# A change to a kernel

A Trainium2 kernel in raw Bass. Each change is traced through the code before it is run; then its result is given, and at the end why.

## The inputs

From the reference program:

~~~python
kernel_name = 'mk_conv_seq_d1_conv_nchw64_c0af1e'
_drawn_inputs = setup_inputs
def setup_inputs(seed: int = 0):
    np.random.seed(seed)
    _w = jnp.asarray
    def _rec_inputs():
        import jax
        import jax.numpy as jnp
        _gk = jax.random.key(seed)
        x = -0.000125 + 0.9999 * jax.random.normal(jax.random.fold_in(_gk, 1), (2, 64, 512, 512), jnp.float32)
        return x
    x = _rec_inputs()
    def _L0_conv_setup():
        import jax, jax.numpy as jnp
        import numpy as np
        from jax import lax
        _REC_LO = np.array([0.23037781330885523, 0.7148465705525415, 0.6308807679295904, -0.02798376941698385, -0.18703481171888114, 0.030841381835986965, 0.032883011666982945, -0.010597401784997278], dtype=np.float32)
        _DEC_LO = _REC_LO[::-1].copy()
        _DEC_HI = (_REC_LO * np.array([-1.0, 1.0] * 4, dtype=np.float32)).copy()
        _FLEN = 8
        _K = 0.1
        _LN_EPS = 1e-05
        def _dwt_last(x):
            pad = [(0, 0)] * (x.ndim - 1) + [(_FLEN - 1, _FLEN - 1)]
            xe = jnp.pad(x, pad, mode='symmetric')[..., 1:]
            L = xe.shape[-1]
            lhs = xe.reshape(-1, 1, L)
            rhs = jnp.stack([jnp.asarray(_DEC_LO[::-1]), jnp.asarray(_DEC_HI[::-1])])[:, None, :]
            y = lax.conv_general_dilated(lhs, rhs, window_strides=(2,), padding='VALID')
            y = y.reshape(x.shape[:-1] + (2, y.shape[-1]))
            return (y[..., 0, :], y[..., 1, :])
        def _dwt_axis(x, axis):
            x = jnp.swapaxes(x, axis, -1)
            a, d = _dwt_last(x)
            return (jnp.swapaxes(a, axis, -1), jnp.swapaxes(d, axis, -1))
        key = jax.random.key(seed)
        k1, k2, k3 = jax.random.split(key, 3)
        B, C, H, W = (2, 64, 512, 512)
        x = jax.random.normal(k1, (B, C, H, W), dtype=jnp.float32)
        conv_w = jax.random.normal(k2, (C, C), dtype=jnp.float32) * (1.0 / np.sqrt(C))
        conv_b = jax.random.normal(k3, (C,), dtype=jnp.float32) * 0.01
        ln_w = jnp.ones((C,), dtype=jnp.float32)
        ln_b = jnp.zeros((C,), dtype=jnp.float32)
        return {'x': x, 'conv_w': conv_w, 'conv_b': conv_b, 'ln_w': ln_w, 'ln_b': ln_b}
    _L0_conv_all = _L0_conv_setup()
    _L0_conv_in = {k: v for k, v in _L0_conv_all.items() if k in ('conv_w', 'conv_b', 'ln_w', 'ln_b', )}
    del _L0_conv_all
    return {
        "x": x,
        "L0_conv_conv_w": _L0_conv_in["conv_w"],
        "L0_conv_conv_b": _L0_conv_in["conv_b"],
        "L0_conv_ln_w": _L0_conv_in["ln_w"],
        "L0_conv_ln_b": _L0_conv_in["ln_b"],
    }
def setup_inputs(seed=0):
    import zlib
    import numpy as np
    out = dict(_drawn_inputs(seed))
    spreads = {'L0_conv_ln_w': (1.0, 0.2), 'L0_conv_ln_b': (0.0, 0.1)}
    factors = {'L0_conv_conv_b': 5.937}
    for name, (base, spread) in spreads.items():
        noise = np.random.default_rng([zlib.crc32(name.encode()), seed]).standard_normal(out[name].shape)
        drawn = base * np.exp(spread * noise) if base else spread * noise
        out[name] = jnp.asarray(drawn.astype(out[name].dtype))
    for name, factor in factors.items():
        out[name] = (out[name] * factor).astype(out[name].dtype)
    return out
~~~

## The kernel

This version passes the check below. Parts that the changes do not touch are left out, as marked.

~~~python
from contextlib import ExitStack
import concourse.bass as bass
from concourse import mybir
import numpy as np
F32 = mybir.dt.float32
F32R = mybir.dt.float32r
ALU = mybir.AluOpType
ACT = mybir.ActivationFunctionType
AX = mybir.AxisListType
B, C, H, W = 2, 64, 512, 512
P = 128
NIMG = B * C
TAPS = 8
L = (H + TAPS - 1) // 2
NB = H // P
BW = P // 2 + 3
HB = 64
QW = HB // 2 + 3
HALF = P + 3
MAIN = 2 * P
TAIL = L - MAIN
TIMG = 16
TROWS = 6
TP = TROWS * TIMG
TGROUP = 64
NTAIL = NIMG // TGROUP
LAGS = 9
K_GATE = 0.1
LN_EPS = 1e-5
GATE_ONE = 1.0 + 1e-8 / K_GATE ** 2
MB = 88
MPAD = L + 2
SEG = [(0, 172), (172, 170), (342, 170)]
SEGLOW = [0, 86, L - MB]
PAIRS = L + 1
RG = 4
TPS = B * RG
STEPS = PAIRS // RG
TRIPS = STEPS // 2
WCOLS = 2 * RG
VB = 4
LOW = P // VB // 2
M_LAG = 2
Z_LAG = 5
LAG = TPS + 6
# ... lines 46 to 64 left out
    last = np.zeros((P, TP), np.float32)
# ... lines 66 to 73 left out
    up = np.zeros((MB, W), np.float32)
# ... lines 75 to 81 left out
def first_row(pair):
    return (8097 * pair - 2000) // 4096
# ... lines 84 to 95 left out
def tile_row(pair):
    return 0 if pair == 0 else H - 2 if pair == PAIRS - 1 else first_row(pair)
# ... lines 98 to 102 left out
        for at in (0, LOW):
            mean[p, v, at + 2 * v + p // C] = 1.0 / C
    for t in range(TPS):
        for at in (0, LOW):
# ... lines 107 to 109 left out
def build(nc, x, conv_wt, conv_b, ln_w, ln_b, c_bands, c_up, c_rows, c_mean, c_spread, c_low, out):
    m_dram = nc.dram_tensor("m_scratch", (NIMG, MPAD, L), F32, kind="Internal").ap()
# ... lines 112 to 116 left out
    with ExitStack() as ctx:
        def sb(name, shape, dt=F32):
            return ctx.enter_context(nc.sbuf_tensor(name, shape, dt))
        def sem(name):
            return ctx.enter_context(nc.semaphore(name))
# ... lines 122 to 143 left out
        rec = sb("rec", [P, 2, 4, HALF])
        resid = sb("resid", [P, 4, HALF])
        scaled = sb("scaled", [P, 2, 2, HALF])
        x_rows = sb("x_rows", [P, 2, B, RG // 2, 2, W])
# ... lines 148 to 155 left out
        def part(tensor, rows, at, shape):
            dims = [chr(ord("a") + i) for i in range(len(tensor.shape) - 1)]
            flat = tensor[:].rearrange(f"p {' '.join(dims)} -> p ({' '.join(dims)})")
            n = int(np.prod(shape))
            to = [chr(ord("a") + i) for i in range(len(shape))]
            ap = flat[0:rows, at:at + n].rearrange(f"p ({' '.join(to)}) -> p {' '.join(to)}",
                                                   **dict(zip(to[:-1], shape[:-1])))
            return ap, at + n
        x_in, _ = part(y, P, 0, (2, NB, W))
        hfilt, _ = part(x_rows, P, 2 * TPS * W - 2 * NB * 2 * MAIN, (2, NB, 2, MAIN))
        spread_in, _ = part(x_rows, P, 0, (TPS, P))
        sq, _ = part(y_sq, P, 0, (2, 2, 2, HALF))
        sd, at = part(z, P, 0, (2, 2, 2, 2, HALF))
        energy, at = part(z, P, at, (4, HALF))
        logd, at = part(z, P, at, (4, HALF))
        x_last, _ = part(z, TP, at, (NIMG // TIMG, W))
# ... lines 172 to 179 left out
        banks = ctx.enter_context(nc.psum_tensor("banks", [P, 8, 512], F32))
# ... lines 181 to 186 left out
        ready = sem("ready")
        x_landed = [sem(f"x_landed{i}") for i in range(2)]
        m_stored = [sem(f"m_stored{i}") for i in range(2)]
        tail_in = sem("tail_in")
        tail_stored = sem("tail_stored")
        first_done = sem("first_done")
        upper_done = [sem(f"upper_done{j}") for j in range(4)]
        unit_open = sem("unit_open")
        h_done = sem("h_done")
        h_copied = [sem(f"h_copied{q}") for q in range(NB)]
        w_done = sem("w_done")
        sd_done = [sem(f"sd_done{k}") for k in range(2)]
        folded = sem("folded")
        sq_done = sem("sq_done")
        energy_done = sem("energy_done")
        log_done = sem("log_done")
        rec_done = sem("rec_done")
        resid_done = sem("resid_done")
        scaled_done = sem("scaled_done")
        m_done = sem("m_done")
# ... lines 207 to 228 left out
        NCONST = 10
        WREADY = 1
        block = ctx.enter_context(nc.Block())
        def h_bank(q):
            return banks[:, q, :].rearrange("p (f n) -> p f n", f=2)
        def w_bank(v):
            return banks[:, 4 + v, 0:2 * HALF].rearrange("p (s n) -> p s n", s=2)
        def w_banks(blk):
            return banks[:, 4 + 2 * blk:6 + 2 * blk, 0:2 * HALF].rearrange("p h (s n) -> p h s n", s=2)
        def q_bank(t):
            return banks[0:MB, t % 2, 0:3 * P].rearrange("p (s m) -> p s m", s=3)
        def y_bank(t):
            return banks[:, 2 + t % 4, :]
# ... lines 242 to 246 left out
        def _(sp):
            def load_image(i, u):
                sp.dma_start(x_in[:, u], x_img[i]).then_inc(x_landed[u], 16)
# ... lines 250 to 256 left out
            for col, src in ((b_col, conv_b), (lnw_col, ln_w), (lnb_col, ln_b)):
                sp.dma_start(col[:], bass.AP(src.tensor, 0, [[0, 2], [1, C], [1, 1]])).then_inc(const_in, 16)
            sp.dma_start(b_rows[:], bass.AP(conv_b.tensor, 0, [[0, P], [1, C]])).then_inc(const_in, 16)
            sp.wait_ge(cleared, 1)
            sp.dma_start(m_dram[:, 0, :], zero_row[:]).then_inc(pads_out, 16)
            sp.dma_start(m_dram[:, MPAD - 1, :], zero_row[:]).then_inc(pads_out, 16)
            load_image(1, 1)
            sp.dma_start(tail_band[:], c_bands[0:TP, nb + ns:]).then_inc(tail_in, 16)
            for r in range(TROWS):
                sp.dma_start(x_last[r * TIMG:(r + 1) * TIMG], x_tail[:, :, H - TROWS + r, :]).then_inc(tail_in, 16)
            def store_m(i2, u):
                sp.wait_ge(m_done, 4 * i2 + 2 * u + 2)
                sp.dma_start(m_dram[2 * i2 + u, 1:1 + MAIN, :].rearrange("(k p) n -> p k n", p=P),
                             m_out[:, u]).then_inc(m_stored[u], 16)
            def images(p, store=True):
                for u in range(2):
                    sp.wait_ge(h_done, 8 * p + NB * u - NB)
                    load_image(2 * p + u, u)
                    if store:
                        store_m(p - M_LAG, u)
            for p in range(1, M_LAG):
                images(p, store=False)
            with sp.Fori(M_LAG, NIMG // 2) as p:
                images(p)
            def load_x(step, u, t):
                b, r = t // RG, t % RG
                pair = RG * step + r
                low = tile_row(pair) if isinstance(step, int) else first_row(pair)
                if not (isinstance(step, int) and step < 2):
                    sp.wait_ge(y_done, TPS * step - 2 * TPS + t + 1)
                sp.dma_start(x_rows[r % 2 * C:(r % 2 + 1) * C, u, b, r // 2],
                             x[b, :, bass.ds(low, 2), :]).then_inc(xr_landed[u][b], 16)
            def load_m(step, u, b):
                if not (isinstance(step, int) and step < 2):
                    sp.wait_ge(q_done, TPS * step - 2 * TPS + RG * b + RG)
                for s in range(2):
                    src = m_dram[b * C:(b + 1) * C, bass.ds(RG * step + s, RG), :]
                    sp.dma_start(m_rows[s * C:(s + 1) * C, u, b], src).then_inc(mr_landed[u][b], 16)
            for t in range(RG):
                load_x(0, 0, t)
            sp.wait_ge(pads_out, 32)
            for u in range(2):
                sp.wait_ge(m_stored[u], 16 * (C // 2))
            for u in range(2):
                load_m(u, u, 0)
            for i2 in range(NIMG // 2 - M_LAG, NIMG // 2 - 1):
                for u in range(2):
                    store_m(i2, u)
            for t in range(RG, TPS):
                load_x(0, 0, t)
            sp.wait_ge(w_done, 4 * (NIMG + NTAIL))
            for t in range(TPS):
                load_x(1, 1, t)
            for u in range(2):
                store_m(NIMG // 2 - 1, u)
            for u in range(2):
                sp.wait_ge(m_stored[u], 16 * (NIMG // 2))
            for u in range(2):
                load_m(u, u, 1)
            def step(n, u):
                for t in range(TPS):
                    if t % RG == 0:
                        load_m(n, u, t // RG)
                    load_x(n, u, t)
# ... lines 321 to 354 left out
            def step(n, u):
                for j in range(TPS):
                    store_z(n, u, j)
# ... lines 358 to 368 left out
        def _(pe):
            def h_ready(i2, u, q):
                if q == 0:
                    pe.wait_ge(x_landed[u], 16 * i2 + 16)
                if not (isinstance(i2, int) and 2 * i2 + u == 0):
                    for c in (q, q + 1):
                        pe.wait_ge(h_copied[c], 2 * i2 + u)
            def w_ready(i2, u, blk):
                if not (isinstance(i2, int) and 2 * i2 + u == 0):
                    pe.wait_ge(sd_done[blk], 2 * i2 + u)
            def h_part(u, r, q, k):
                rows, at = slice(HB * r, HB * r + HB), HB // 2 * r
                n = min(QW, MAIN - HB * k - at)
                for c in range(2):
                    last = nc.tensor.matmul(h_bank(q)[HB * c:HB * c + HB, :, HB * k + at:HB * k + at + n],
                                            x_in[rows, u, k, P * q + HB * c:P * q + HB * c + HB],
                                            bands[rows, k, :, at:at + n], start=(r == 0 and k == 0),
                                            stop=(r == 1 and k == NB - 1), skip_group_check=True)
                return last
            def w_part(u, r, v, k):
                rows, at = slice(HB * r, HB * r + HB), HB // 2 * r
                blk, q, f = v // 2, 2 * (v % 2) + k // 2, k % 2
                for c in range(2):
                    last = nc.tensor.matmul(w_bank(v)[HB * c:HB * c + HB, :, HB * (k // 2) + at:HB * (k // 2) + at + QW],
                                            hfilt[rows, u, q, 1 - f, P * blk + HB * c:P * blk + HB * c + HB],
                                            sums[rows, q, f, :, at:at + QW], start=(r == 0 and k == 0),
                                            stop=(r == 1 and k == 3), skip_group_check=True)
                return last
            def upper(i2, u, n):
                n2, v, unit, k = i2 + u, 1 - u, n // 4, n % 4
                if n % 8 == 0:
                    if unit < NB:
                        h_ready(n2, v, unit)
                    else:
                        w_ready(i2, u, unit // 2 - 2)
                    pe.sem_inc(unit_open, 1)
                last = h_part(v, 0, unit, k) if unit < NB else w_part(u, 0, unit - NB, k)
                if n % 8 == 7:
                    last.then_inc(first_done if isinstance(i2, int) and i2 < 0 else upper_done[n // 8], 1)
            def lower(i2, u, n):
                v, unit, k = 1 - u, n // 4, n % 4
                if n % 8 == 0:
                    if isinstance(i2, int) and i2 < 0:
                        pe.wait_ge(first_done, n // 8 + 1)
                    elif isinstance(i2, int) and i2 == NIMG // 2 - 1 and u == 1:
                        pe.wait_ge(upper_done[n // 8], NIMG)
                    else:
                        pe.wait_ge(upper_done[n // 8], 2 * i2 + u + 1)
                    pe.sem_inc(unit_open, 1)
                last = h_part(v, 1, unit, k) if unit < NB else w_part(u, 1, unit - NB, k)
                if k == 3:
                    last.then_inc(h_done if unit < NB else w_done, 1)
            def step(i2, u, first=False, after=True):
                for n in range(8 * NB):
                    if after or n >= 4 * NB:
                        upper(i2, u, n)
                    if n < LAGS and not first:
                        lower(i2 - 1 + u, 1 - u, 8 * NB - LAGS + n)
                    elif n >= LAGS and (after or n >= 4 * NB + LAGS):
                        lower(i2, u, n - LAGS)
            pe.wait_ge(bands_in, 16)
            for n in range(4 * NB):
                upper(-1, 1, n)
                if n >= LAGS:
                    lower(-1, 1, n - LAGS)
            for n in range(4 * NB - LAGS, 4 * NB):
                lower(-1, 1, n)
            pe.wait_ge(sums_in, 16)
            step(0, 0, first=True)
            step(0, 1)
            with pe.Fori(1, NIMG // 2 - 1) as p:
                step(p, 0)
                step(p, 1)
            step(NIMG // 2 - 1, 0)
            step(NIMG // 2 - 1, 1, after=False)
            for n in range(LAGS):
                lower(NIMG // 2 - 1, 1, 8 * NB - LAGS + n)
            def h_tail(i):
                for q in range(NB):
                    pe.wait_ge(h_copied[q], NIMG + i)
                    for j in range(TGROUP // TIMG):
                        o = banks[:, q, 0:TGROUP // TIMG * TP].rearrange("p (f k n j i) -> p f k n j i", f=2, k=2, n=TAIL, j=2)
# ... lines 451 to 502 left out
            def up(p, k):
                o = y_bank(k)
                pe.wait_ge(q_copied, 2 * TPS * p + k + 1)
                for s, (w0, n) in enumerate(SEG):
                    for part in (q_hi, q_lo):
                        last = nc.tensor.matmul(o[:, w0:w0 + n], part[:, k % 2, s, :], up_w[:, w0:w0 + n],
                                                start=False, stop=(s == 2 and part is q_lo), skip_group_check=True)
                last.then_inc(y_done, 1)
# ... lines 511 to 528 left out
            def trip(p, first=False, last=False):
                tiles = TPS if last else 2 * TPS
                for k in range(tiles):
# ... lines 532 to 539 left out
                    if not (first and k < LAG):
                        spread(p, k - LAG, first)
                    up(p, k)
            pe.wait_ge(ready, WREADY)
            for bank_user in (*h_copied, *sd_done):
                pe.wait_ge(bank_user, NIMG + NTAIL)
            conv_m(0, 0)
            trip(0, first=True)
# ... lines 548 to 554 left out
        def _(act):
            nc.scalar.preload_act_table_set("natural_log_exp_and_others")
            act.wait_ge(cleared, 1)
            def copy_h(i2, u, q, n=2 * MAIN):
                act.wait_ge(h_done, 8 * i2 + NB * u + q + 1)
                if q == 1 and not (isinstance(i2, int) and i2 == 0):
                    act.wait_ge(w_done, 8 * i2 + 4 * u - 4)
                nc.scalar.copy(hfilt[:, u, q].rearrange("p f n -> p (f n)")[:, 0:n], banks[:, q, 0:n]).then_inc(h_copied[q], 1)
            def copy_sd(i2, u, blk):
                act.wait_ge(w_done, 8 * i2 + 4 * u + 2 * blk + 2)
                if blk == 0 and not (isinstance(i2, int) and i2 == 0):
                    act.wait_ge(scaled_done, 2 * i2 + u - 1)
                nc.scalar.copy(sd[:, u, blk].rearrange("p h s n -> p h (s n)"),
                               banks[:, 4 + 2 * blk:6 + 2 * blk, 0:2 * HALF]).then_inc(sd_done[blk], 1)
            def squares(i2, u):
                act.wait_ge(folded, 2 * i2 + u + 1)
                if not (isinstance(i2, int) and 2 * i2 + u == 0):
                    act.wait_ge(energy_done, 2 * i2 + u)
                nc.scalar.activation(sq, sd[:, u], ACT.Square, scale=0.5 ** 0.5 / K_GATE).then_inc(sq_done, 1)
            def log(i2, u):
                act.wait_ge(energy_done, 2 * i2 + u + 1)
                if not (isinstance(i2, int) and 2 * i2 + u == 0):
                    act.wait_ge(rec_done, 2 * i2 + u)
                nc.scalar.activation(logd, energy, ACT.Ln, bias=gate_one[:]).then_inc(log_done, 1)
            def exp(i2, u):
                act.wait_ge(log_done, 2 * i2 + u + 1)
                if not (isinstance(i2, int) and i2 == 0):
                    act.wait_ge(m_done, 4 * i2 + 2 * u - 2)
                nc.scalar.activation(rec[:, u], logd, ACT.Exp, scale=-1.0).then_inc(rec_done, 1)
            def step(i2, u, before=True, after=True):
                n2, b2, v = i2 + u, i2 - 1 + u, 1 - u
                if before:
                    copy_sd(b2, v, 1)
                if after:
                    copy_h(n2, v, 1)
                if before:
                    squares(b2, v)
                if after:
                    copy_h(n2, v, 3)
                if before:
                    log(b2, v)
                copy_sd(i2, u, 0)
                if before:
                    exp(b2, v)
            for q in (1, 3):
                copy_h(0, 0, q)
            step(0, 0, before=False)
            step(0, 1)
            with act.Fori(1, NIMG // 2 - 1) as p:
                step(p, 0)
                step(p, 1)
            step(NIMG // 2 - 1, 0)
            step(NIMG // 2 - 1, 1, after=False)
            copy_sd(NIMG // 2 - 1, 1, 1)
            for i in range(NTAIL):
                for q in (1, 3):
                    copy_h(NIMG // 2, i, q, TGROUP // TIMG * TP)
            squares(NIMG // 2 - 1, 1)
            log(NIMG // 2 - 1, 1)
            exp(NIMG // 2 - 1, 1)
            for i in range(NTAIL):
                for blk in range(2):
                    copy_sd(NIMG // 2, i, blk)
                squares(NIMG // 2, i)
                log(NIMG // 2, i)
                exp(NIMG // 2, i)
            def copy_q(p, k):
                act.wait_ge(q_done, 2 * TPS * p + k + 1)
                if not (isinstance(p, int) and p == 0 and k < 2):
                    act.wait_ge(y_done, 2 * TPS * p + k - 1)
                nc.scalar.copy(q_hi[:, k % 2], q_bank(k)).then_inc(qhi_done, 1)
            def square_y(p, k):
# ... lines 627 to 662 left out
        def _(dve):
            nc.vector.memset(gate_one[:], GATE_ONE)
            nc.vector.memset(ln_eps[:], LN_EPS)
            nc.vector.memset(zero_row[:], 0.0).then_inc(cleared, 1)
            def copy_h(i2, u, q, n=2 * MAIN):
                dve.wait_ge(h_done, 8 * i2 + NB * u + q + 1)
                if q == 0 and not (isinstance(i2, int) and i2 == 0):
                    dve.wait_ge(w_done, 8 * i2 + 4 * u - 4)
                nc.vector.tensor_copy(hfilt[:, u, q].rearrange("p f n -> p (f n)")[:, 0:n], banks[:, q, 0:n]
                                      ).then_inc(h_copied[q], 1)
            def fold(i2, u):
                for done in sd_done:
                    dve.wait_ge(done, 2 * i2 + u + 1)
                nc.vector.tensor_tensor(sd[:, u, :, 1, :, 0:HALF - P], sd[:, u, :, 0, :, P:HALF],
                                        sd[:, u, :, 1, :, 0:HALF - P], ALU.add).then_inc(folded, 1)
            def energies(i2, u):
                dve.wait_ge(sq_done, 2 * i2 + u + 1)
                if not (isinstance(i2, int) and 2 * i2 + u == 0):
                    dve.wait_ge(resid_done, 2 * i2 + u)
                parts = sq.rearrange("p k h s n -> p (k h) s n")
                nc.vector.tensor_tensor(energy, parts[:, :, 0], parts[:, :, 1], ALU.add).then_inc(energy_done, 1)
            def gate(i2, u, part):
                n = 2 * i2 + u + 1
                if part == 0:
                    dve.wait_ge(rec_done, n)
                    nc.vector.scalar_tensor_tensor(resid[:], energy, GATE_ONE, rec[:, u],
                                                   ALU.add, ALU.mult).then_inc(resid_done, 1)
                if part == 1:
                    dve.wait_ge(resid_done, n)
                    nc.vector.scalar_tensor_tensor(scaled[:].rearrange("p k h n -> p (k h) n"), resid[:], -2.0,
                                                   sd[:, u].rearrange("p k h s n -> p (k h) s n")[:, :, 0],
                                                   ALU.add, ALU.mult).then_inc(scaled_done, 1)
                if part == 2:
                    dve.wait_ge(scaled_done, n)
                    if isinstance(i2, int) and i2 >= NIMG // 2:
                        dve.wait_ge(m_stored[u], 16 * (NIMG // 2))
                    elif not (isinstance(i2, int) and i2 == 0):
                        dve.wait_ge(m_stored[u], 16 * i2)
                    r = rec[:, u].rearrange("p (k h) n -> p k h n", k=2)
                    nc.vector.tensor_tensor(m_out[:, u, :, 0:P], scaled[:, :, 0, 0:P], r[:, :, 0, 0:P], ALU.mult
                                            ).then_inc(m_done, 1)
                    nc.vector.tensor_tensor(m_out[:, u, :, P:L], scaled[:, :, 1], r[:, :, 1], ALU.mult
                                            ).then_inc(m_done, 1)
            def step(i2, u, before=True, after=True):
                n2, b2, v = i2 + u, i2 - 1 + u, 1 - u
                two_before = not (isinstance(i2, int) and 2 * i2 + u < 2)
                if before:
                    fold(b2, v)
                if two_before:
                    gate(i2 - 1, u, 0)
                    gate(i2 - 1, u, 1)
                if after:
                    copy_h(n2, v, 0)
                if two_before:
                    gate(i2 - 1, u, 2)
                if after:
                    copy_h(n2, v, 2)
                if before:
                    energies(b2, v)
# ... lines 722 to 733 left out
            dve.wait_ge(dve_chain, 2)
            nc.vector.tensor_tensor(b_scaled[:], b_cent[:], lnw_col[:], ALU.mult).then_inc(ready, 1)
            step(0, 0, before=False)
            step(0, 1)
            with dve.Fori(1, NIMG // 2 - 1) as p:
                step(p, 0)
                step(p, 1)
            step(NIMG // 2 - 1, 0)
            step(NIMG // 2 - 1, 1, after=False)
            fold(NIMG // 2 - 1, 1)
            for part in range(3):
                gate(NIMG // 2 - 1, 0, part)
            for i in range(NTAIL):
                for q in (0, 2):
                    copy_h(NIMG // 2, i, q, TGROUP // TIMG * TP)
            energies(NIMG // 2 - 1, 1)
            for part in range(3):
                gate(NIMG // 2 - 1, 1, part)
            for i in range(NTAIL):
                fold(NIMG // 2, i)
                energies(NIMG // 2, i)
                for part in range(3):
                    gate(NIMG // 2, i, part)
            def row_weights_of(p, u, first=False):
                if not first:
                    dve.wait_ge(q_done, 2 * TPS * p + TPS * u - TPS)
                f = rows_f[:, bass.ds((2 * p + u) * WCOLS, WCOLS)]
                nc.vector.tensor_tensor(w_rows[:, u], f.unsqueeze(2).to_broadcast([P, WCOLS, C]),
                                        w_cent[:].unsqueeze(1).to_broadcast([P, WCOLS, C]),
                                        ALU.mult).then_inc(wr_done, 1)
# ... lines 764 to 858 left out
_INS = ['x', 'L0_conv_conv_w', 'L0_conv_conv_b', 'L0_conv_ln_w', 'L0_conv_ln_b']
_OUTS = [((B, C, H, W), 'float32')]
def kernel(**inputs):
# ... lines 862 to 872 left out
    for name, a in given:
        a = _np.ascontiguousarray(a)
        arrays[f"in_{name}_dram"] = a
        args.append(nc.dram_tensor(f"in_{name}_dram", a.shape, _mybir.dt.from_np(a.dtype), kind="ExternalInput").ap())
    for i, (shape, dtype) in enumerate(_OUTS):
        dt = _mybir.dt.from_np(_np.dtype(dtype))
        args.append(nc.dram_tensor(f"out_{i}_dram", shape, dt, kind="ExternalOutput").ap())
# ... lines 880 to 884 left out
~~~

## The check

Each version is built for the chip and then run in the instruction-level simulator with its race detector on. The run must end, and the outputs must be finite and agree with the reference within bounds. A version can fail by a data race, a semaphore race, a deadlock, NaN or inf, wrong values, a read of memory that it has not written, or a refusal by the build. The simulator fills memory that was never written with NaN and refuses most reads of bytes that still belong to an earlier tile.

## Change 1, to the kernel above

~~~diff
--- before.py
+++ after.py
@@ -40,7 +40,8 @@
 WCOLS = 2 * RG
 VB = 4
 LOW = P // VB // 2
-M_LAG = 2
+XB = 4
+M_LAG = 2 * XB
 Z_LAG = 5
 LAG = TPS + 6
 def filter_bands():
@@ -161,14 +162,14 @@
             ap = flat[0:rows, at:at + n].rearrange(f"p ({' '.join(to)}) -> p {' '.join(to)}",
                                                    **dict(zip(to[:-1], shape[:-1])))
             return ap, at + n
-        x_in, _ = part(y, P, 0, (2, NB, W))
+        x_in, _ = part(y, P, 0, (XB, NB, W))
         hfilt, _ = part(x_rows, P, 2 * TPS * W - 2 * NB * 2 * MAIN, (2, NB, 2, MAIN))
         spread_in, _ = part(x_rows, P, 0, (TPS, P))
         sq, _ = part(y_sq, P, 0, (2, 2, 2, HALF))
-        sd, at = part(z, P, 0, (2, 2, 2, 2, HALF))
+        sd, at = part(z, P, 0, (XB, 2, 2, 2, HALF))
         energy, at = part(z, P, at, (4, HALF))
         logd, at = part(z, P, at, (4, HALF))
-        x_last, _ = part(z, TP, at, (NIMG // TIMG, W))
+        x_last, _ = part(x_rows, TP, 0, (NIMG // TIMG, W))
         var = sb("var", [P, W])
         lvar = sb("lvar", [P, W])
         r_try = sb("r_try", [P, W])
@@ -185,7 +186,7 @@
         pads_out = sem("pads_out")
         dve_chain = sem("dve_chain")
         ready = sem("ready")
-        x_landed = [sem(f"x_landed{i}") for i in range(2)]
+        x_landed = [sem(f"x_landed{i}") for i in range(XB)]
         m_stored = [sem(f"m_stored{i}") for i in range(2)]
         tail_in = sem("tail_in")
         tail_stored = sem("tail_stored")
@@ -260,23 +261,24 @@
             sp.wait_ge(cleared, 1)
             sp.dma_start(m_dram[:, 0, :], zero_row[:]).then_inc(pads_out, 16)
             sp.dma_start(m_dram[:, MPAD - 1, :], zero_row[:]).then_inc(pads_out, 16)
-            load_image(1, 1)
+            for i in range(1, XB):
+                load_image(i, i)
+            sp.wait_ge(ready, WREADY)
             sp.dma_start(tail_band[:], c_bands[0:TP, nb + ns:]).then_inc(tail_in, 16)
             for r in range(TROWS):
                 sp.dma_start(x_last[r * TIMG:(r + 1) * TIMG], x_tail[:, :, H - TROWS + r, :]).then_inc(tail_in, 16)
-            def store_m(i2, u):
-                sp.wait_ge(m_done, 4 * i2 + 2 * u + 2)
-                sp.dma_start(m_dram[2 * i2 + u, 1:1 + MAIN, :].rearrange("(k p) n -> p k n", p=P),
+            def store_m(i, u):
+                sp.wait_ge(m_done, 2 * i + 2)
+                sp.dma_start(m_dram[i, 1:1 + MAIN, :].rearrange("(k p) n -> p k n", p=P),
                              m_out[:, u]).then_inc(m_stored[u], 16)
             def images(p, store=True):
-                for u in range(2):
-                    sp.wait_ge(h_done, 8 * p + NB * u - NB)
-                    load_image(2 * p + u, u)
+                for k in range(XB):
+                    sp.wait_ge(h_done, NB * XB * p + NB * k - NB * XB + NB)
+                    load_image(XB * p + k, k)
                     if store:
-                        store_m(p - M_LAG, u)
-            for p in range(1, M_LAG):
-                images(p, store=False)
-            with sp.Fori(M_LAG, NIMG // 2) as p:
+                        store_m(XB * p + k - M_LAG, k % 2)
+            images(1, store=False)
+            with sp.Fori(2, NIMG // XB) as p:
                 images(p)
             def load_x(step, u, t):
                 b, r = t // RG, t % RG
@@ -292,23 +294,19 @@
                 for s in range(2):
                     src = m_dram[b * C:(b + 1) * C, bass.ds(RG * step + s, RG), :]
                     sp.dma_start(m_rows[s * C:(s + 1) * C, u, b], src).then_inc(mr_landed[u][b], 16)
-            for t in range(RG):
-                load_x(0, 0, t)
             sp.wait_ge(pads_out, 32)
             for u in range(2):
                 sp.wait_ge(m_stored[u], 16 * (C // 2))
             for u in range(2):
                 load_m(u, u, 0)
-            for i2 in range(NIMG // 2 - M_LAG, NIMG // 2 - 1):
-                for u in range(2):
-                    store_m(i2, u)
-            for t in range(RG, TPS):
+            for i in range(NIMG - M_LAG, NIMG):
+                store_m(i, i % 2)
+            sp.wait_ge(h_done, NB * (NIMG + NTAIL))
+            for t in range(TPS):
                 load_x(0, 0, t)
             sp.wait_ge(w_done, 4 * (NIMG + NTAIL))
             for t in range(TPS):
                 load_x(1, 1, t)
-            for u in range(2):
-                store_m(NIMG // 2 - 1, u)
             for u in range(2):
                 sp.wait_ge(m_stored[u], 16 * (NIMG // 2))
             for u in range(2):
@@ -367,82 +365,89 @@
                     pool.wait_ge(z_stored[1][b][i], 16 * (PAIRS // 2))
         @block.tensor
         def _(pe):
-            def h_ready(i2, u, q):
+            def h_ready(i4, k, q):
                 if q == 0:
-                    pe.wait_ge(x_landed[u], 16 * i2 + 16)
-                if not (isinstance(i2, int) and 2 * i2 + u == 0):
+                    pe.wait_ge(x_landed[k], 16 * i4 + 16)
+                if not (isinstance(i4, int) and XB * i4 + k == 0):
                     for c in (q, q + 1):
-                        pe.wait_ge(h_copied[c], 2 * i2 + u)
-            def w_ready(i2, u, blk):
-                if not (isinstance(i2, int) and 2 * i2 + u == 0):
-                    pe.wait_ge(sd_done[blk], 2 * i2 + u)
-            def h_part(u, r, q, k):
+                        pe.wait_ge(h_copied[c], XB * i4 + k)
+            def w_ready(i4, k, blk):
+                if not (isinstance(i4, int) and XB * i4 + k == 0):
+                    pe.wait_ge(sd_done[blk], XB * i4 + k)
+            def h_part(s, r, q, k):
                 rows, at = slice(HB * r, HB * r + HB), HB // 2 * r
                 n = min(QW, MAIN - HB * k - at)
                 for c in range(2):
                     last = nc.tensor.matmul(h_bank(q)[HB * c:HB * c + HB, :, HB * k + at:HB * k + at + n],
-                                            x_in[rows, u, k, P * q + HB * c:P * q + HB * c + HB],
+                                            x_in[rows, s, k, P * q + HB * c:P * q + HB * c + HB],
                                             bands[rows, k, :, at:at + n], start=(r == 0 and k == 0),
                                             stop=(r == 1 and k == NB - 1), skip_group_check=True)
                 return last
-            def w_part(u, r, v, k):
+            def w_part(s, r, v, k):
                 rows, at = slice(HB * r, HB * r + HB), HB // 2 * r
                 blk, q, f = v // 2, 2 * (v % 2) + k // 2, k % 2
                 for c in range(2):
                     last = nc.tensor.matmul(w_bank(v)[HB * c:HB * c + HB, :, HB * (k // 2) + at:HB * (k // 2) + at + QW],
-                                            hfilt[rows, u, q, 1 - f, P * blk + HB * c:P * blk + HB * c + HB],
+                                            hfilt[rows, s % 2, q, 1 - f, P * blk + HB * c:P * blk + HB * c + HB],
                                             sums[rows, q, f, :, at:at + QW], start=(r == 0 and k == 0),
                                             stop=(r == 1 and k == 3), skip_group_check=True)
                 return last
-            def upper(i2, u, n):
-                n2, v, unit, k = i2 + u, 1 - u, n // 4, n % 4
+            def upper(i4, s, n):
+                unit, k = n // 4, n % 4
+                i5, v = (i4, s + 1) if s < XB - 1 else (i4 + 1, 0)
                 if n % 8 == 0:
                     if unit < NB:
-                        h_ready(n2, v, unit)
+                        h_ready(i5, v, unit)
                     else:
-                        w_ready(i2, u, unit // 2 - 2)
+                        w_ready(i4, s, unit // 2 - 2)
                     pe.sem_inc(unit_open, 1)
-                last = h_part(v, 0, unit, k) if unit < NB else w_part(u, 0, unit - NB, k)
+                last = h_part(v, 0, unit, k) if unit < NB else w_part(s, 0, unit - NB, k)
                 if n % 8 == 7:
-                    last.then_inc(first_done if isinstance(i2, int) and i2 < 0 else upper_done[n // 8], 1)
-            def lower(i2, u, n):
-                v, unit, k = 1 - u, n // 4, n % 4
+                    last.then_inc(first_done if isinstance(i4, int) and i4 < 0 else upper_done[n // 8], 1)
+            def lower(i4, s, n):
+                v, unit, k = (s + 1) % XB, n // 4, n % 4
                 if n % 8 == 0:
-                    if isinstance(i2, int) and i2 < 0:
+                    if isinstance(i4, int) and i4 < 0:
                         pe.wait_ge(first_done, n // 8 + 1)
-                    elif isinstance(i2, int) and i2 == NIMG // 2 - 1 and u == 1:
-                        pe.wait_ge(upper_done[n // 8], NIMG)
                     else:
-                        pe.wait_ge(upper_done[n // 8], 2 * i2 + u + 1)
+                        whole = isinstance(i4, int) and i4 == NIMG // XB - 1 and s == XB - 1
+                        pe.wait_ge(upper_done[n // 8], NIMG if whole else XB * i4 + s + 1)
                     pe.sem_inc(unit_open, 1)
-                last = h_part(v, 1, unit, k) if unit < NB else w_part(u, 1, unit - NB, k)
+                last = h_part(v, 1, unit, k) if unit < NB else w_part(s, 1, unit - NB, k)
                 if k == 3:
                     last.then_inc(h_done if unit < NB else w_done, 1)
-            def step(i2, u, first=False, after=True):
+            def step(i4, s, first=False, after=True):
                 for n in range(8 * NB):
                     if after or n >= 4 * NB:
-                        upper(i2, u, n)
+                        upper(i4, s, n)
                     if n < LAGS and not first:
-                        lower(i2 - 1 + u, 1 - u, 8 * NB - LAGS + n)
+                        if s:
+                            lower(i4, s - 1, 8 * NB - LAGS + n)
+                        else:
+                            lower(i4 - 1, XB - 1, 8 * NB - LAGS + n)
                     elif n >= LAGS and (after or n >= 4 * NB + LAGS):
-                        lower(i2, u, n - LAGS)
+                        lower(i4, s, n - LAGS)
             pe.wait_ge(bands_in, 16)
             for n in range(4 * NB):
-                upper(-1, 1, n)
+                upper(-1, XB - 1, n)
                 if n >= LAGS:
-                    lower(-1, 1, n - LAGS)
+                    lower(-1, XB - 1, n - LAGS)
             for n in range(4 * NB - LAGS, 4 * NB):
-                lower(-1, 1, n)
+                lower(-1, XB - 1, n)
             pe.wait_ge(sums_in, 16)
-            step(0, 0, first=True)
-            step(0, 1)
-            with pe.Fori(1, NIMG // 2 - 1) as p:
-                step(p, 0)
-                step(p, 1)
-            step(NIMG // 2 - 1, 0)
-            step(NIMG // 2 - 1, 1, after=False)
+            for s in range(XB):
+                step(0, s, first=s == 0)
+            with pe.Fori(1, NIMG // XB - 1) as p:
+                for s in range(XB):
+                    step(p, s)
+            for s in range(XB - 1):
+                step(NIMG // XB - 1, s)
+            for copied in h_copied:
+                pe.wait_ge(copied, NIMG)
+            pe.sem_inc(unit_open, 1)
+            step(NIMG // XB - 1, XB - 1, after=False)
             for n in range(LAGS):
-                lower(NIMG // 2 - 1, 1, 8 * NB - LAGS + n)
+                lower(NIMG // XB - 1, XB - 1, 8 * NB - LAGS + n)
             def h_tail(i):
                 for q in range(NB):
                     pe.wait_ge(h_copied[q], NIMG + i)
@@ -537,9 +542,9 @@
                         conv_m(p, k + 1)
                     if k % 2 == 0:
                         conv_x(k)
+                    up(p, k)
                     if not (first and k < LAG):
                         spread(p, k - LAG, first)
-                    up(p, k)
             pe.wait_ge(ready, WREADY)
             for bank_user in (*h_copied, *sd_done):
                 pe.wait_ge(bank_user, NIMG + NTAIL)
@@ -555,69 +560,80 @@
         def _(act):
             nc.scalar.preload_act_table_set("natural_log_exp_and_others")
             act.wait_ge(cleared, 1)
-            def copy_h(i2, u, q, n=2 * MAIN):
-                act.wait_ge(h_done, 8 * i2 + NB * u + q + 1)
-                if q == 1 and not (isinstance(i2, int) and i2 == 0):
-                    act.wait_ge(w_done, 8 * i2 + 4 * u - 4)
-                nc.scalar.copy(hfilt[:, u, q].rearrange("p f n -> p (f n)")[:, 0:n], banks[:, q, 0:n]).then_inc(h_copied[q], 1)
-            def copy_sd(i2, u, blk):
-                act.wait_ge(w_done, 8 * i2 + 4 * u + 2 * blk + 2)
-                if blk == 0 and not (isinstance(i2, int) and i2 == 0):
-                    act.wait_ge(scaled_done, 2 * i2 + u - 1)
-                nc.scalar.copy(sd[:, u, blk].rearrange("p h s n -> p h (s n)"),
+            def copy_h(i4, s, q, n=2 * MAIN):
+                i = XB * i4 + s
+                act.wait_ge(h_done, NB * i + q + 1)
+                if q == 1 and not (isinstance(i, int) and i < 2):
+                    act.wait_ge(w_done, 4 * i - 4)
+                nc.scalar.copy(hfilt[:, s % 2, q].rearrange("p f n -> p (f n)")[:, 0:n], banks[:, q, 0:n]
+                               ).then_inc(h_copied[q], 1)
+            def copy_sd(i4, s, blk):
+                i = XB * i4 + s
+                act.wait_ge(w_done, 4 * i + 2 * blk + 2)
+                if blk == 0 and not (isinstance(i, int) and i < XB):
+                    act.wait_ge(scaled_done, i - XB + 1)
+                nc.scalar.copy(sd[:, s, blk].rearrange("p h s n -> p h (s n)"),
                                banks[:, 4 + 2 * blk:6 + 2 * blk, 0:2 * HALF]).then_inc(sd_done[blk], 1)
-            def squares(i2, u):
-                act.wait_ge(folded, 2 * i2 + u + 1)
-                if not (isinstance(i2, int) and 2 * i2 + u == 0):
-                    act.wait_ge(energy_done, 2 * i2 + u)
-                nc.scalar.activation(sq, sd[:, u], ACT.Square, scale=0.5 ** 0.5 / K_GATE).then_inc(sq_done, 1)
-            def log(i2, u):
-                act.wait_ge(energy_done, 2 * i2 + u + 1)
-                if not (isinstance(i2, int) and 2 * i2 + u == 0):
-                    act.wait_ge(rec_done, 2 * i2 + u)
+            def squares(i4, s):
+                i = XB * i4 + s
+                act.wait_ge(folded, i + 1)
+                if not (isinstance(i, int) and i == 0):
+                    act.wait_ge(energy_done, i)
+                nc.scalar.activation(sq, sd[:, s], ACT.Square, scale=0.5 ** 0.5 / K_GATE).then_inc(sq_done, 1)
+            def log(i4, s):
+                i = XB * i4 + s
+                act.wait_ge(energy_done, i + 1)
+                if not (isinstance(i, int) and i == 0):
+                    act.wait_ge(rec_done, i)
                 nc.scalar.activation(logd, energy, ACT.Ln, bias=gate_one[:]).then_inc(log_done, 1)
-            def exp(i2, u):
-                act.wait_ge(log_done, 2 * i2 + u + 1)
-                if not (isinstance(i2, int) and i2 == 0):
-                    act.wait_ge(m_done, 4 * i2 + 2 * u - 2)
-                nc.scalar.activation(rec[:, u], logd, ACT.Exp, scale=-1.0).then_inc(rec_done, 1)
-            def step(i2, u, before=True, after=True):
-                n2, b2, v = i2 + u, i2 - 1 + u, 1 - u
-                if before:
-                    copy_sd(b2, v, 1)
+            def exp(i4, s):
+                i = XB * i4 + s
+                act.wait_ge(log_done, i + 1)
+                if not (isinstance(i, int) and i < 2):
+                    act.wait_ge(m_done, 2 * i - 2)
+                nc.scalar.activation(rec[:, s % 2], logd, ACT.Exp, scale=-1.0).then_inc(rec_done, 1)
+            def ago(i4, s, n):
+                return (i4, s - n) if s >= n else (i4 - 1, s - n + XB)
+            def step(i4, s, after=True):
+                one, two = (not (isinstance(i4, int) and XB * i4 + s < n) for n in (1, 2))
+                ahead = ago(i4 + 1, s, XB - 1)
+                if one:
+                    copy_sd(*ago(i4, s, 1), 1)
+                if two:
+                    squares(*ago(i4, s, 2))
                 if after:
-                    copy_h(n2, v, 1)
-                if before:
-                    squares(b2, v)
+                    copy_h(*ahead, 1)
+                if two:
+                    log(*ago(i4, s, 2))
                 if after:
-                    copy_h(n2, v, 3)
-                if before:
-                    log(b2, v)
-                copy_sd(i2, u, 0)
-                if before:
-                    exp(b2, v)
+                    copy_h(*ahead, 3)
+                if two:
+                    exp(*ago(i4, s, 2))
+                copy_sd(i4, s, 0)
+            last = NIMG // XB - 1
             for q in (1, 3):
                 copy_h(0, 0, q)
-            step(0, 0, before=False)
-            step(0, 1)
-            with act.Fori(1, NIMG // 2 - 1) as p:
-                step(p, 0)
-                step(p, 1)
-            step(NIMG // 2 - 1, 0)
-            step(NIMG // 2 - 1, 1, after=False)
-            copy_sd(NIMG // 2 - 1, 1, 1)
+            for s in range(XB):
+                step(0, s)
+            with act.Fori(1, last) as p:
+                for s in range(XB):
+                    step(p, s)
+            for s in range(XB):
+                step(last, s, after=s < XB - 1)
+            copy_sd(last, XB - 1, 1)
             for i in range(NTAIL):
                 for q in (1, 3):
-                    copy_h(NIMG // 2, i, q, TGROUP // TIMG * TP)
-            squares(NIMG // 2 - 1, 1)
-            log(NIMG // 2 - 1, 1)
-            exp(NIMG // 2 - 1, 1)
+                    copy_h(last + 1, i, q, TGROUP // TIMG * TP)
+            for s in range(XB - 2, XB):
+                squares(last, s)
+                log(last, s)
+                exp(last, s)
             for i in range(NTAIL):
                 for blk in range(2):
-                    copy_sd(NIMG // 2, i, blk)
-                squares(NIMG // 2, i)
-                log(NIMG // 2, i)
-                exp(NIMG // 2, i)
+                    copy_sd(last + 1, i, blk)
+                squares(last + 1, i)
+                log(last + 1, i)
+                exp(last + 1, i)
             def copy_q(p, k):
                 act.wait_ge(q_done, 2 * TPS * p + k + 1)
                 if not (isinstance(p, int) and p == 0 and k < 2):
@@ -664,61 +680,64 @@
             nc.vector.memset(gate_one[:], GATE_ONE)
             nc.vector.memset(ln_eps[:], LN_EPS)
             nc.vector.memset(zero_row[:], 0.0).then_inc(cleared, 1)
-            def copy_h(i2, u, q, n=2 * MAIN):
-                dve.wait_ge(h_done, 8 * i2 + NB * u + q + 1)
-                if q == 0 and not (isinstance(i2, int) and i2 == 0):
-                    dve.wait_ge(w_done, 8 * i2 + 4 * u - 4)
-                nc.vector.tensor_copy(hfilt[:, u, q].rearrange("p f n -> p (f n)")[:, 0:n], banks[:, q, 0:n]
+            def copy_h(i4, s, q, n=2 * MAIN):
+                i = XB * i4 + s
+                dve.wait_ge(h_done, NB * i + q + 1)
+                if q == 0 and not (isinstance(i, int) and i < 2):
+                    dve.wait_ge(w_done, 4 * i - 4)
+                nc.vector.tensor_copy(hfilt[:, s % 2, q].rearrange("p f n -> p (f n)")[:, 0:n], banks[:, q, 0:n]
                                       ).then_inc(h_copied[q], 1)
-            def fold(i2, u):
+            def fold(i4, s):
                 for done in sd_done:
-                    dve.wait_ge(done, 2 * i2 + u + 1)
-                nc.vector.tensor_tensor(sd[:, u, :, 1, :, 0:HALF - P], sd[:, u, :, 0, :, P:HALF],
-                                        sd[:, u, :, 1, :, 0:HALF - P], ALU.add).then_inc(folded, 1)
-            def energies(i2, u):
-                dve.wait_ge(sq_done, 2 * i2 + u + 1)
-                if not (isinstance(i2, int) and 2 * i2 + u == 0):
-                    dve.wait_ge(resid_done, 2 * i2 + u)
+                    dve.wait_ge(done, XB * i4 + s + 1)
+                nc.vector.tensor_tensor(sd[:, s, :, 1, :, 0:HALF - P], sd[:, s, :, 0, :, P:HALF],
+                                        sd[:, s, :, 1, :, 0:HALF - P], ALU.add).then_inc(folded, 1)
+            def energies(i4, s):
+                i = XB * i4 + s
+                dve.wait_ge(sq_done, i + 1)
+                if not (isinstance(i, int) and i == 0):
+                    dve.wait_ge(resid_done, i)
                 parts = sq.rearrange("p k h s n -> p (k h) s n")
                 nc.vector.tensor_tensor(energy, parts[:, :, 0], parts[:, :, 1], ALU.add).then_inc(energy_done, 1)
-            def gate(i2, u, part):
-                n = 2 * i2 + u + 1
+            def gate(i4, s, part):
+                i, u = XB * i4 + s, s % 2
                 if part == 0:
-                    dve.wait_ge(rec_done, n)
+                    dve.wait_ge(rec_done, i + 1)
                     nc.vector.scalar_tensor_tensor(resid[:], energy, GATE_ONE, rec[:, u],
                                                    ALU.add, ALU.mult).then_inc(resid_done, 1)
                 if part == 1:
-                    dve.wait_ge(resid_done, n)
+                    dve.wait_ge(resid_done, i + 1)
                     nc.vector.scalar_tensor_tensor(scaled[:].rearrange("p k h n -> p (k h) n"), resid[:], -2.0,
-                                                   sd[:, u].rearrange("p k h s n -> p (k h) s n")[:, :, 0],
+                                                   sd[:, s].rearrange("p k h s n -> p (k h) s n")[:, :, 0],
                                                    ALU.add, ALU.mult).then_inc(scaled_done, 1)
                 if part == 2:
-                    dve.wait_ge(scaled_done, n)
-                    if isinstance(i2, int) and i2 >= NIMG // 2:
-                        dve.wait_ge(m_stored[u], 16 * (NIMG // 2))
-                    elif not (isinstance(i2, int) and i2 == 0):
-                        dve.wait_ge(m_stored[u], 16 * i2)
+                    dve.wait_ge(scaled_done, i + 1)
+                    if not (isinstance(i, int) and i < 2):
+                        dve.wait_ge(m_stored[u], 16 * (XB // 2) * i4 + 16 * (s // 2))
                     r = rec[:, u].rearrange("p (k h) n -> p k h n", k=2)
                     nc.vector.tensor_tensor(m_out[:, u, :, 0:P], scaled[:, :, 0, 0:P], r[:, :, 0, 0:P], ALU.mult
                                             ).then_inc(m_done, 1)
                     nc.vector.tensor_tensor(m_out[:, u, :, P:L], scaled[:, :, 1], r[:, :, 1], ALU.mult
                                             ).then_inc(m_done, 1)
-            def step(i2, u, before=True, after=True):
-                n2, b2, v = i2 + u, i2 - 1 + u, 1 - u
-                two_before = not (isinstance(i2, int) and 2 * i2 + u < 2)
-                if before:
-                    fold(b2, v)
-                if two_before:
-                    gate(i2 - 1, u, 0)
-                    gate(i2 - 1, u, 1)
+            def ago(i4, s, n):
+                return (i4, s - n) if s >= n else (i4 - 1, s - n + XB)
+            def step(i4, s, after=True):
+                one, two, three = (not (isinstance(i4, int) and XB * i4 + s < n) for n in (1, 2, 3))
+                ahead = ago(i4 + 1, s, XB - 1)
                 if after:
-                    copy_h(n2, v, 0)
-                if two_before:
-                    gate(i2 - 1, u, 2)
+                    copy_h(*ahead, 0)
+                if three:
+                    gate(*ago(i4, s, 3), 0)
+                if two:
+                    energies(*ago(i4, s, 2))
                 if after:
-                    copy_h(n2, v, 2)
-                if before:
-                    energies(b2, v)
+                    copy_h(*ahead, 2)
+                if three:
+                    gate(*ago(i4, s, 3), 1)
+                    gate(*ago(i4, s, 3), 2)
+                if one:
+                    fold(*ago(i4, s, 1))
+            last = NIMG // XB - 1
             for q in (0, 2):
                 copy_h(0, 0, q)
             dve.wait_ge(const_in, 16 * NCONST)
@@ -733,27 +752,28 @@
                                            ).then_inc(dve_chain, 1)
             dve.wait_ge(dve_chain, 2)
             nc.vector.tensor_tensor(b_scaled[:], b_cent[:], lnw_col[:], ALU.mult).then_inc(ready, 1)
-            step(0, 0, before=False)
-            step(0, 1)
-            with dve.Fori(1, NIMG // 2 - 1) as p:
-                step(p, 0)
-                step(p, 1)
-            step(NIMG // 2 - 1, 0)
-            step(NIMG // 2 - 1, 1, after=False)
-            fold(NIMG // 2 - 1, 1)
-            for part in range(3):
-                gate(NIMG // 2 - 1, 0, part)
+            for s in range(XB):
+                step(0, s)
+            with dve.Fori(1, last) as p:
+                for s in range(XB):
+                    step(p, s)
+            for s in range(XB):
+                step(last, s, after=s < XB - 1)
             for i in range(NTAIL):
                 for q in (0, 2):
-                    copy_h(NIMG // 2, i, q, TGROUP // TIMG * TP)
-            energies(NIMG // 2 - 1, 1)
+                    copy_h(last + 1, i, q, TGROUP // TIMG * TP)
+            fold(last, XB - 1)
             for part in range(3):
-                gate(NIMG // 2 - 1, 1, part)
+                gate(last, 1, part)
+            for s in range(XB - 2, XB):
+                energies(last, s)
+                for part in range(3):
+                    gate(last, s, part)
             for i in range(NTAIL):
-                fold(NIMG // 2, i)
-                energies(NIMG // 2, i)
+                fold(last + 1, i)
+                energies(last + 1, i)
                 for part in range(3):
-                    gate(NIMG // 2, i, part)
+                    gate(last + 1, i, part)
             def row_weights_of(p, u, first=False):
                 if not first:
                     dve.wait_ge(q_done, 2 * TPS * p + TPS * u - TPS)
~~~

### Trace

1. Hunks in order.
 - Constants: `XB = 4`, `M_LAG = 8`, now counted in images.
 - Buffers: `x_in` has four slots in `y`; `sd` four slots in `z`; `x_last` moves from `z` to `x_rows` at offset 0.
 - `x_landed` becomes four semaphores.
 - SP: four preloads, a new wait on `ready`, `store_m` by image, loads in fours, and first-phase tail and second-phase prefetches reordered.
 - PE: indices by four, a new wait for `h_copied` at NIMG before the last step, and `up` before `spread` in `trip`.
 - ACT and DVE: the chain is restaged one, two and three images back.

2. Sizes. HALF = 131 and L = 259. One `sd` slot is 2·2·2·131 = 1048 floats, so four take 4192. `energy` and `logd` take 524 each, ending at 5240 floats. Before, `sd` 2096 + 1048 + `x_last` 8·512 = 4096 ended at 7240, so `z` holds the new use. `x_in` needs 4·4·512 = 8192 floats in `y`, against 4096 before. The declaration of `y` is left out. `part` slices `flat[0:rows, at:at + n]` and then rearranges to fixed sizes, so a short `y` would be refused. `z` holds at least 7240; `y` for a pipelined second phase plausibly has VB-sized groups, but the printed lines do not give it.

3. `x_last` in `x_rows`. `x_rows` is 2·2·2·2·512 = 8192 floats. `hfilt` begins at 2·8·512 − 2·4·2·256 = 8192 − 4096 = 4096 and fills the rest. `x_last` occupies 0..4096, so they are disjoint. `spread_in` occupies 0..8·128 = 1024, which overlaps `x_last`. It is a setup area; the new `sp.wait_ge(ready, WREADY)` stands before the `x_last` loads. `ready` is incremented by DVE's `b_scaled`, after `const_in` at 16·NCONST. Does `ready` follow the last read of `spread_in`? The setup lines between are left out; `dve.wait_ge(dve_chain, 2)` precedes `b_scaled`. DVE runs setup in order, and the wait is evidently placed for this overlap; the reader itself is unseen.

4. Could that SP wait deadlock? DVE reaches `ready` after `copy_h(0, 0, 0)` and `(0, 0, 2)`, needing `h_done` 1 and 3 from PE on image 0. Image 0 is loaded earlier on SP in lines left out, and constants are issued before the wait on SP. PE's prologue waits `bands_in`, `x_landed[0]` and `first_done`, the last its own. No item of these needs a later SP instruction, so the wait ends.

5. x slots. `images(p)`, slot k, waits `h_done` ≥ 16p + 4k − 12. For p = 1, k = 0 that is 4: image 0 finished H, and the load of image 4 goes to slot 0. For k = 3 it is 16, image 3 finished. Last p = 31, k = 3: 496 = image 123 finished, loading 127 into slot 3. Every earlier reader is closed by `h_done`, in PE order. PE waits `x_landed[k]` ≥ 16·i4 + 16; slot reuse allows only one load in flight per semaphore, because the next load waits for H of the previous image, which waited on the landing.

6. SP stores. `images(p)` stores image 4p + k − 8 after waiting `m_done` ≥ 2i + 2. Loop p = 2..31 stores 0..119; the remainder 120..127. `m_stored[u]` gains 16 per image of parity u. DVE `gate` part 2 waits 16·2·i4 + 16·(s//2): image i = 4 gives 32, meaning images 0 and 2 stored. Image 7 gives 32 + 16 = 48: images 1, 3, 5. This is exact. For tail i4 = 32: s = 0 gives 1024 = 16·64, and s = 1 the same. NTAIL = 2, so s is 0 or 1 and all stores are covered.

7. Is there a cycle between SP and DVE? SP loads image 4p + k and then waits for image 4p + k − 8 to be gated. At loop p = 2, k = 0: load 8 waits H of image 4, then store 0 waits `m_done` 2. DVE gates image 0 in step 3. In step 3 DVE does `copy_h(4)` first, needing H of image 4, which is already loaded. Store of j is issued after load j + 8 is issued, which needs H(j + 4). Gate of j + 2 needs store j and sits in step j + 5, whose `copy_h` for image j + 6 precedes it. H(j + 4) is complete by then. Loads up to j + 7 have been issued earlier. No circular need appears.

8. PE with the copies. In step i PE does H of i + 1 and W of i. Upper W units need `sd_done[blk]` ≥ i (image i − 1 copied) and `hfilt` of i copied. Where does W wait for `h_copied` of image i? `h_ready` for unit q at image i + 1 waits `h_copied[q]` and `[q+1]` ≥ i + 1, so images 0..i are copied. q takes 0 and 2 since n % 8 == 0. All four quarters are covered before the W units. In the last step with `after=False` no `h_ready` runs, and the new wait `h_copied` ≥ NIMG = 128 closes that gap. Previously nothing printed served this, so the added `pe.sem_inc(unit_open, 1)` matches the pattern.

9. That new wait precedes `step(31, 3)`, whose first nine iterations hold `lower(31, 2, 23..31)`: leftover W lowers of image 126. Do copies of image 127 need them? `copy_h` of 127, q = 0 or 1, waits `w_done` ≥ 4·127 − 4 = 504: W of images 0..125. Leftover lowers of image 126 give 505..508, so 504 is already met. But DVE and ACT order must also let those copies be reached. `copy_h(127)` is in step 126. H of 127 is done in lowers 0..15 of step 126, which were issued by n = 24. ACT step 126: `copy_sd(125, 1)` needs `w_done` 4·125 + 4 = 504, met. `squares(124)` needs fold(124), at DVE step 125's end. `copy_h(127, 1)`, `log(124)`, then `copy_h(127, 3)`. `log(124)` needs energies(124), in DVE step 126 after gate(123, 0).

10. DVE step 126: `copy_h(127, 0)`; gate(123, 0) needs exp(123), in ACT step 125; energies(124) needs squares(124); `copy_h(127, 2)`. DVE step 125 must finish first: its fold(124) needs both `sd_done` of 124: blk 1 from ACT step 125. ACT step 125 ends in `copy_sd(125, 0)` needing `w_done` 4·125 + 2 = 502, from step 125 and leftovers in step 126. None needs W of 126. The wait is reachable.

11. Steady cross-engine order. ACT step i: `copy_sd(i−1, 1)`, squares(i−2), copies of i + 1, log(i−2), exp(i−2), `copy_sd(i, 0)`. DVE step i: copy 0, gate0(i−3), energies(i−2), copy 2, gate1, gate2, fold(i−1). squares(i−2) needs fold(i−2) from DVE step i − 1. Energies(i−2) needs squares(i−2). log needs energies. exp(i−2) needs `m_done` ≥ 2(i−2) − 2: images ≤ i − 4, gated in DVE step i − 1. fold(i−1) needs `copy_sd(i−1, 1)`. `squares` overwriting `sq` waits `energy_done` ≥ i. Energies overwrite `energy` after `resid_done` i, meaning gate0 of the previous image, and after log of the previous image: gate0 waited `rec_done`, downstream of that log. The order is acyclic.

12. Buffer reuse: `copy_sd(i, 0)` waits `scaled_done` ≥ i − 3: image i − 4 scaled, the slot's last reader. At step i the gate1 of i − 4 is in DVE step i − 1. blk 1 follows blk 0 on ACT after that wait. `squares` read of the slot precedes `scaled` through the chain. `resid` overwritten by gate0(i) on DVE after gate1(i−1): the same-engine readers come in strict FIFO, and gate2 of i − 1 waited `scaled_done` ≥ i, so the read had finished. `scaled` overwritten by gate1(i): gate2(i−1) reads it on the same engine, with gate0(i), energies and fold in between. The write follows a wait on `resid_done` from an instruction after gate2 on the FIFO queue.

13. Tail. DVE after its steps: gate(124) was done in step 127 and gate(125) is `gate(last, 1)`, then energies(126), gate(126), energies(127), gate(127). ACT after steps: tail H copies, squares(126), log, exp, then 127. exp(126) needs `m_done` 2·126 − 2 = 250: images ≤ 124. squares(127) needs energies(126) and fold(127), which DVE places before. Does step(last, 3) on DVE complete? energies(125) needs squares(125) in ACT step 127, with fold(125) in DVE step 126. Yes. For the tail, `copy_sd(32, 0, 0)` waits `scaled_done` ≥ 125 and uses slot 0 of image 124, agreeing.
 `copy_h(32, i, q)` for i = 0 waits `w_done` ≥ 508 for q 0 and 1: image 126. Tail 1 waits 512: image 127. Both match the `hfilt` slot's last reader.

14. SP end. `load_m(u, u, 0)` follows `m_stored` ≥ 16·32 each: 64 images, and the loop has stored 120. `store_m` 120..127 now come before x loads, with `m_done` up to 256 reached independent of SP except `m_stored`. Then `h_done` ≥ 4·130 = 520 guards `x_last`, whose readers are the H tail matmuls, before `load_x(0, 0, t)` writes u = 0, floats 0..4096. u = 1 is `hfilt`, guarded by `w_done` 520. `tail_in` is consumed in `h_tail`, partly unseen. x slots in `y` and `sd` in `z` against the second phase: PE waits `h_copied` and `sd_done` at NIMG + NTAIL, and `y` writes descend from PE's conv. `z` is first written from normalise, unseen, after that on engines whose first phase has ended. GpSimd use of `z` would descend likewise.

15. `trip` swap: `up(p, k)` now precedes `spread(p, k − LAG)`. `up` waits `q_copied` ≥ 16p + k + 1 and writes `y_bank(k)` = bank 2 + k % 4 with `start=False`, so it adds to what `conv_x` put there. Its bank guard is thus ahead of `conv_x`, left out, and `spread` feeds statistics of a tile 14 earlier. Could `q_copied` for tile k need `spread` of k − 14? ACT `copy_q` waits q_done and `y_done` of k − 2; its queue position relative to `spread`-dependent work is left out. Before the change `spread(k − 14)` came ahead, so a consumer that waits for `spread` before `copy_q(k)` would stick. With 14 tiles of lag, the consumer being queued that early is not shown.

16. `unit_open` increments: it has no printed waiter and only PE increments it, so the extra one changes no printed count. The `upper_done` wait with `whole` keeps NIMG for image 127: upper_done[0] and [1] belong to H units, never lowered in that step, and W units reach 128.

17. Weighing. No printed line yields a fault. The riskiest accesses are `x_last` over `spread_in`, closed by `sp.wait_ge(ready, WREADY)`, and the four-slot `sd`, closed by `act.wait_ge(scaled_done, i - XB + 1)`. Residual risk lies in the unseen size of `y`, the unseen reader of `spread_in`, and the `trip` order. The forecast is a pass.

Verdict before the run: it passes the check (chance of passing: 72 in 100).

### Result

The version passed the check. It also gave the right result on a Trainium2 chip.

## Why change 1 passed

A near version failed with a data race:

~~~text
RaceCondition: Single-core race (core 0)
READ(x_rows) without proper synchronization with prior op WRITE(x_rows) which is DVE instruction #1009, but this READ is only synchronized with DVE instructions through #1008.
Prior Instruction I-4762 : DVE TensorCopy wait:S[h_done]>=511 out=[dt.float32@x_rows_set+7168:[[8192, 128], [1, 512]]] in=[dt.float32@banks_set+1024:[[4096, 128], [1, 512]]]  update:S[h_copied2]++1
[cut]
~~~

From that version to this one:

~~~diff
--- before.py
+++ after.py
@@ -441,6 +441,10 @@
                 for s in range(XB):
                     step(p, s)
-            for s in range(XB):
-                step(NIMG // XB - 1, s, after=s < XB - 1)
+            for s in range(XB - 1):
+                step(NIMG // XB - 1, s)
+            for copied in h_copied:
+                pe.wait_ge(copied, NIMG)
+            pe.sem_inc(unit_open, 1)
+            step(NIMG // XB - 1, XB - 1, after=False)
             for n in range(LAGS):
                 lower(NIMG // XB - 1, XB - 1, 8 * NB - LAGS + n)
~~~

The easiest place to break is the last PE step. `step(NIMG // XB - 1, XB - 1, after=False)` skips the H uppers, so `h_ready` and its `h_copied` waits never run before the W units read `hfilt` for image 127. The new loop `pe.wait_ge(copied, NIMG)` supplies all four quarters.

The near version lacked that loop. Its message names the DVE copy waiting on `h_done` >= 511 = 4·127 + 2 + 1, so q = 2 of image 127. It writes at 7168 = 4096 + 2048 + 1024, which is slot 1, quarter 2. The reader is not named, but is likely a W matmul of image 127.

The kernel before had the same gap, closed indirectly. PE's `sd_done[0]` wait at 127 is met by ACT's `copy_sd` of image 126. ACT queued that after its own copies and after a `log` that waited for `energies`, which DVE queued after both of its copies.

The new DVE `step` puts `energies` before `copy_h(*ahead, 2)`, so the chain now ends one DVE instruction short. #1008 is likely that `energies`, and #1009 the copy. The rule comes from the code and the message: each read of what another engine wrote needs a wait chain that includes its writer. The near version on a chip: not run.

The trace in hindsight. Step 8 decided it: it saw that `h_ready` is skipped with `after=False` and named the `h_copied` wait as the closing line. It is false in "Previously nothing printed served this": before, `energies` stood after both DVE copies, so `sd_done[0]` at 127 implied them. Step 9 is false in "Leftover lowers of image 126 give 505..508": unit 4 ends at n = 19, inside the step, so leftovers 23..31 give 506..508. Step 11 lists both ACT copies of image i + 1 before `log`; `copy_h(*ahead, 3)` stands after `log`, as step 9 has it, and its conclusion is unaffected. Step 17 ranked `x_last` and `sd` above this access. Steps 2, 3, 14 and 15 leaned on left-out lines; the pass settles their doubts about the size of `y`, the `spread_in` reader and the `up`/`spread` order for this run.

To carry over. When a software pipeline is restaged, check the peeled last step for waits that it skips, and trace whether the indirect chain that covered them still ends after the writer once instructions on another engine swap places.
